# A change to a kernel

A Trainium2 kernel in raw Bass. Each change is traced through the code before it is run; then its result is given, and at the end why.

## The inputs

From the reference program:

~~~python
kernel_name = 'mk_xattn_ffn_d1_seqx_r2_2a8f8b'
~~~

The reference program's inputs, by name, type and shape:

~~~text
x: float32 [32, 256, 512]
ctx_1024: float32 [32, 256, 512]
mask_SxS2_bk0: bool [256, 256]
L0_xattn_wq: float32 [512, 512]
L0_xattn_bq: float32 [512]
L0_xattn_wk: float32 [512, 512]
L0_xattn_bk: float32 [512]
L0_xattn_wv: float32 [512, 512]
L0_xattn_bv: float32 [512]
L0_xattn_wo: float32 [512, 512]
L0_xattn_bo: float32 [512]
L0_ffn_w_gate: float32 [512, 8]
L0_ffn_c_fc: float32 [8, 512, 1536]
L0_ffn_c_proj: float32 [8, 768, 512]
~~~

## The kernel

This version passes the check below. Parts that the changes do not touch are left out, as marked.

~~~python
import concourse.bass as bass
from concourse import mybir
F32 = mybir.dt.float32
F32R = mybir.dt.float32r
BF16 = mybir.dt.bfloat16
I32 = mybir.dt.int32
U32 = mybir.dt.uint32
U8 = mybir.dt.uint8
ALU = mybir.AluOpType
ACT = mybir.ActivationFunctionType
X_AXIS = mybir.AxisListType.X
P = 128
BATCH, SEQ, D = 32, 256, 512
HEADS, DK = 16, 32
TILES = SEQ // P
DC = D // P
HPC = P // DK
TOKENS = BATCH * SEQ
EXPERTS, TOP_K, CAPACITY = 8, 2, 2048
DFF = 3 * D
GATE = DFF // 2
MC = GATE // P
SLOTS = CAPACITY // P
CHUNK = 512
CT = CHUNK // P
GROUPS = P // DK
QUARTERED = 16 * GROUPS * GROUPS
CHUNKS = CAPACITY // CHUNK
AHEAD = 2
PIECE = 2
PIECES = MC // PIECE
LN_EPS = 1e-5
MASKED = 1e9
OVER = float(1 << 20)
SCALE = float(DK) ** -0.5
RING = 8
PASSES = ((0, 0), (0, 1), (1, 0))
HALVES = 2
W_ORDER = (1, 0, 2, 3)
def need(eng, sem, value):
    if isinstance(value, int) and value <= 0:
        return
    eng.wait_ge(sem, value)
def is_step(n, number):
    return isinstance(n, int) and n == number
def settle(eng):
    eng.nop(nofuse=True)
def attention_block(nc, x, ctx_t, mask, w_attn, b_qk, b_v, b_o, w_gate, out, xn2_rows, table):
# ... lines 49 to 52 left out
    with ExitStack() as stack:
        def sb(name, shape, dt=F32):
            return stack.enter_context(nc.sbuf_tensor(name, shape, dt))
        def ps(name, shape):
            return stack.enter_context(nc.psum_tensor(name, shape, F32))
        def sem(name):
            return stack.enter_context(nc.semaphore(name))
# ... lines 60 to 71 left out
        before = sb("before", [P, P], BF16)
# ... lines 73 to 76 left out
        tok_ids = sb("tok_ids", [P, TILES])
# ... lines 78 to 106 left out
        top = sb("top", [P, TILES, 8])
        top_at = sb("top_at", [P, TILES, 8], U32)
        top_id = sb("top_id", [P, TILES, TOP_K])
        chosen = sb("chosen", [P, TILES, TOP_K, EXPERTS])
        member = sb("member", [P, TILES, EXPERTS], BF16)
        members_before = sb("members_before", [P, EXPERTS], BF16)
        fall = sb("fall", [P, TILES, 8])
        weight_exp = sb("weight_exp", [P, TILES, 8])
        weight_sum = sb("weight_sum", [P, TILES])
        weight_inv = sb("weight_inv", [P, TILES])
        over = sb("over", [P, TILES, EXPERTS])
        place = sb("place", [P, TILES, EXPERTS])
        place_k = sb("place_k", [P, TILES, TOP_K, EXPERTS])
        place_f = sb("place_f", [P, TILES, TOP_K])
        place_i = sb("place_i", [P, TILES, TOP_K], I32)
        rec = sb("rec", [P, TILES, TOP_K, 2], I32)
        scores_ps = [ps(f"scores_ps{r}", [P, TILES, SEQ]) for r in range(HPC)]
        attn_ps = ps("attn_ps", [P, 512])
        bank_a = ps("bank_a", [P, 512])
        bank_b = ps("bank_b", [P, 512])
        bank_c = ps("bank_c", [P, 512])
        setup_loaded = sem("setup_loaded")
# ... lines 129 to 184 left out
        fall_ready = sem("fall_ready")
        weight_exped = sem("weight_exped")
        place_full = sem("place_full")
        place_used = sem("place_used")
        place_step = sem("place_step")
        rec_ready = sem("rec_ready")
        rec_stored = sem("rec_stored")
        STEPS = range(-2, BATCH + 3)
        def has(n):
            return 0 <= n < BATCH
        def load_c(eng, b):
            need(eng, ct_split, b * DC)
            settle(eng)
            eng.dma_start(cin[:, :, :], ctx_t[b]).then_inc(c_loaded, 16)
        def load_x(eng, b):
            need(eng, xn_ready, b - 1)
            need(eng, xbo_ready, (b - 1) * TILES)
            settle(eng)
            eng.dma_start(xin[:, b % 2, :, :], x_rows[b]).then_inc(x_loaded[b % 2], 16)
        with nc.Block() as block:
            @block.sync
            def _(sp):
                def load_w(i):
                    sp.dma_start(w_raw[i], w_attn[W_ORDER[i]]).then_inc(w_loaded[i], 16)
                def move(g):
                    need(sp, attended, g - 1)
                    for a in range(GROUPS):
                        settle(sp)
                        sp.wait_ge(turned, g // 2 * GROUPS + a + 1)
                        for j in range(GROUPS):
                            sp.dma_start(probs_m[a * DK:(a + 1) * DK, j, :],
                                         blocks[j * DK:(j + 1) * DK, a, :]).then_inc(moved, 16)
                load_x(sp, 0)
                load_c(sp, 0)
                load_w(0)
                sp.wait_ge(wg_cleared, 1)
                sp.dma_start(wg[:, :, 0:EXPERTS], w_gate).then_inc(setup_loaded, 16)
                sp.dma_start(bias_qk[:, :, :], b_qk).then_inc(setup_loaded, 16)
                sp.dma_start(bias_v[:, :], b_v).then_inc(setup_loaded, 16)
                sp.dma_start(bias_o[:, :], b_o).then_inc(setup_loaded, 16)
                sp.dma_start(mask_u8[:, :, :], mask.rearrange("(t p) k -> p t k", p=P)).then_inc(setup_loaded, 16)
                load_w(1)
                load_w(2)
                sp.wait_ge(pool_const, 8)
                for e in range(EXPERTS):
                    sp.dma_start(table[e * CAPACITY:(e + 1) * CAPACITY, :].rearrange(
                        "(p s) r -> p s r", p=P), default_rec[:, :, :]).then_inc(defaults_stored, 16)
                sp.dma_start(out[TOKENS:TOKENS + P, :], zeros).then_inc(defaults_stored, 16)
                sp.dma_start(xn2_rows[TOKENS:TOKENS + P, :], zeros).then_inc(defaults_stored, 16)
                sp.wait_ge(w_split, 1)
                load_w(3)
                for g in range(0, BATCH * DC, 2):
                    move(g)
                sp.wait_ge(defaults_stored, 16 * (EXPERTS + 2))
                sp.wait_ge(x2_stored, 16 * BATCH)
                sp.wait_ge(xn2_stored, 16 * BATCH)
            @block.gpsimd
            def _(pool):
                nc.gpsimd.memset(wg[:, :, :], 0.0).then_inc(wg_cleared, 1)
                nc.gpsimd.memset(ident[:, :], 0.0).then_inc(pool_const, 1)
                nc.gpsimd.memset(before[:, :], 0.0).then_inc(pool_const, 1)
                nc.gpsimd.memset(zeros, 0.0).then_inc(pool_const, 1)
                nc.gpsimd.iota(default_rec[:, :, 0], pattern=[[0, SLOTS]], base=TOKENS,
                               channel_multiplier=1).then_inc(pool_const, 1)
                nc.gpsimd.iota(default_rec[:, :, 1], pattern=[[0, SLOTS]], base=0,
                               channel_multiplier=0).then_inc(pool_const, 1)
                nc.gpsimd.memset(half_pow[:, :], -0.5).then_inc(pool_const, 1)
                pool.wait_ge(pool_const, 6)
                nc.gpsimd.affine_select(out=ident[:, :], in_=ident[:, :], compare_op=ALU.not_equal, fill=1.0,
# ... lines 254 to 256 left out
                nc.gpsimd.iota(expert_ids[:, :], pattern=[[1, EXPERTS]], base=0, channel_multiplier=0,
                               allow_small_or_imprecise_dtypes=True).then_inc(pool_const, 1)
                nc.gpsimd.iota(list_base[:, :, :], pattern=[[0, TILES], [CAPACITY, EXPERTS]], base=0,
                               channel_multiplier=0, allow_small_or_imprecise_dtypes=True).then_inc(pool_const, 1)
                nc.gpsimd.iota(tok_ids[:, :], pattern=[[P, TILES]], base=0, channel_multiplier=1,
                               allow_small_or_imprecise_dtypes=True).then_inc(pool_const, 1)
                nc.gpsimd.memset(sum_parts[:, :], 0.0).then_inc(sum_parts_ready, 1)
                for c in range(DC):
                    pool.wait_ge(sum_parts_ready, c + 1)
                    nc.gpsimd.affine_select(out=sum_parts[:, :], in_=sum_parts[:, :], compare_op=ALU.not_equal,
                                            fill=1.0, base=-c * DK, pattern=[[-1, EXPERTS]],
                                            channel_multiplier=1).then_inc(sum_parts_ready, 1)
                def records(b, i):
                    t, k = divmod(i, TOP_K)
                    pool.wait_ge(rec_ready, b + 1)
                    settle(pool)
                    nc.gpsimd.indirect_dma_start(
                        out=table[:, :],
                        out_offset=bass.IndirectOffsetOnAxis(ap=place_i[:, t, k:k + 1].bitcast(U32), axis=0),
                        in_=rec[:, t, k, :], in_offset=None, bounds_check=EXPERTS * CAPACITY - 1,
                        oob_is_err=False).then_inc(rec_stored, 16)
                def root(which, b, var_done, chain, rstd_done, used):
                    pool.wait_ge(var_done, b + 1)
                    need(pool, used, b)
                    settle(pool)
                    nc.gpsimd.tensor_scalar(shifted[:, which, :], moments[:, which, :, 1], LN_EPS, 0.0,
                                            ALU.add, ALU.add).then_inc(chain, 1)
                    pool.wait_ge(chain, b + 1)
                    nc.gpsimd.tensor_tensor(rstd[:, which, :], shifted[:, which, :], half_pow[:, :],
                                            ALU.pow).then_inc(rstd_done, 1)
                def split_c(b, c):
                    if c == 0:
                        pool.wait_ge(c_loaded, b * 16 + 16)
                        need(pool, v_full, TILES * (b - 1))
                        settle(pool)
                    nc.gpsimd.tensor_scalar(ct[0][:, b % 2, c, :], cin[:, c, :], 1.0, 1.0, ALU.mult,
                                            ALU.mult).then_inc(ct_hi_done, 1)
                    pool.wait_ge(ct_hi_done, b * DC + c + 1)
# ... lines 295 to 307 left out
                def scale(g):
                    r = g % RING
                    pool.wait_ge(inverted, g + 1)
                    settle(pool)
                    for t in range(TILES):
                        last = nc.gpsimd.tensor_scalar(probs[:, r, t, :], probs[:, r, t, :],
                                                       row_inv[:, r, t:t + 1], 1.0, ALU.mult, ALU.mult)
                    last.then_inc(normed, 1)
                def step(n):
                    if n == -2:
                        root(0, 0, ln1_var, ln1_chain, ln1_rstd, xn_ready)
                    for c in range(DC):
                        g = n * HEADS + c * HPC
                        if c == 1 and has(n - 3):
                            if n == 3:
                                pool.wait_ge(defaults_stored, 16 * (EXPERTS + 2))
                            for i in range(TILES * TOP_K):
                                records(n - 3, i)
                        if c == 2 and has(n + 2):
                            for i in range(DC):
                                split_c(n + 2, i)
                        if c == 3 and has(n):
                            add_bias(n)
                        if has(n):
                            for r in range(2 if c == 3 else 3):
                                scale(g + r)
                        if c == 0 and has(n + 1) and n >= 0:
                            root(0, n + 1, ln1_var, ln1_chain, ln1_rstd, xn_ready)
                        if c == 3 and has(n - 1):
                            root(1, n - 1, ln2_var, ln2_chain, ln2_rstd, xn2_ready)
                        if has(n):
                            for r in range(2 if c == 3 else 3, HPC):
                                scale(g + r)
                for n in STEPS:
                    step(n)
                pool.wait_ge(rec_stored, 16 * TILES * TOP_K * BATCH)
            @block.scalar
            def _(act):
                def weights_hi(i):
                    m = W_ORDER[i]
                    act.wait_ge(w_loaded[i], 16)
                    nc.scalar.activation(w_hi[:, m, :, :], w_raw[i], ACT.Copy,
                                         scale=1.0 if m else -SCALE).then_inc(w_hi_done, 1)
                def x_hi(b, t):
                    if t == 0:
                        need(act, q_full, b * 2)
                    act.wait_ge(xt_full, b * TILES + t + 1)
                    nc.scalar.copy(xt[0][:, :, t * P:(t + 1) * P], bank_a[:, :].rearrange(
                        "p (c i) -> p c i", c=DC)).then_inc(xt_hi_done, 1)
                def x2t_out(b, t):
                    if t == 0:
                        act.wait_ge(x2_stored, b * 16 + 16)
                    act.wait_ge(x2t_full, b * TILES + t + 1)
                    nc.scalar.copy(x2t[:, :, t * P:(t + 1) * P], bank_a[:, :].rearrange(
                        "p (c i) -> p c i", c=DC)).then_inc(x2t_ready, 1)
# ... lines 363 to 372 left out
                def v_out(b, t):
                    act.wait_ge(v_full, b * TILES + t + 1)
                    if t == 0:
                        need(act, attended, (b - 1) * DC)
                    nc.scalar.copy(v[:, b % 2, t, :], (bank_b, bank_c)[t][:, :]).then_inc(v_ready, 1)
                def turned_out(g, r):
                    act.wait_ge(pe_turned, g // 2 * HPC + r + 1)
                    if r == 0:
                        need(act, attended, g - 1)
                    nc.scalar.copy(probs_t[:, r, :, :], scores_ps[r][:, :, :]).then_inc(pe_copied, 1)
                def attn_hi(g):
                    c = g % DC
                    act.wait_ge(attended, g // 2 * 2 + 2)
                    if c == 0:
                        need(act, wo_full, g // DC * TILES)
                    nc.scalar.activation(at[0][:, c, :], attn_ps[:, c % 2 * SEQ:(c % 2 + 1) * SEQ], ACT.Identity,
                                         bias=bias_v[:, c:c + 1]).then_inc(at_hi_done, 1)
                def exponents(g):
                    r = g % RING
                    act.wait_ge(masked, g + 1)
                    for t in range(TILES):
                        last = nc.scalar.activation(probs[:, r, t, :], probs[:, r, t, :],
                                                    ACT.Exp, scale=-1.0, bias=low[:, r, t:t + 1],
                                                    accum_out=row_sum[:, r, t:t + 1])
                    last.then_inc(exped, 1)
                def step(n):
# ... lines 399 to 469 left out
                    if late:
                        act.wait_ge(fall_ready, n - 1)
                        nc.scalar.activation(weight_exp[:, :, :], fall[:, :, :], ACT.Exp).then_inc(weight_exped, 1)
                    if heads:
                        exponents(h + 3 * HPC + 2)
# ... lines 475 to 485 left out
            def _(dve):
                nc.vector.memset(ones[:, :], 1.0).then_inc(dve_const, 1)
                nc.vector.memset(members_before[:, :], 0.0).then_inc(dve_const, 1)
                ROUTE = 16
                def moments_of(which, b, source, chain, var_done):
                    for t in range(TILES):
                        nc.vector.bn_stats(stats[:, which, t, :], source[:, t, :]).then_inc(chain, 1)
                    dve.wait_ge(chain, (b + 1) * TILES)
                    settle(dve)
                    for t in range(TILES):
                        last = nc.vector.bn_aggr(moments[:, which, t, :], stats[:, which, t, :])
                    last.then_inc(var_done, 1)
                def normalise(which, source, dst, done):
                    for t in range(TILES):
                        last = nc.vector.tensor_scalar(dst[:, t, :], source[:, t, :], moments[:, which, t, 0:1],
                                                       rstd[:, which, t:t + 1], ALU.subtract, ALU.mult)
                    last.then_inc(done, 1)
                def normalise_x(b):
                    dve.wait_ge(ln1_rstd, b + 1)
                    need(dve, xt_full, b * TILES)
                    normalise(0, xin[:, b % 2], xn, xn_ready)
                def normalise_x2(b):
                    dve.wait_ge(ln2_rstd, b + 1)
                    need(dve, xn2_stored, b * 16)
                    need(dve, x2t_full, b * TILES)
                    normalise(1, x2, xn2, xn2_ready)
                def moments_x(b):
                    dve.wait_ge(x_loaded[b % 2], 16 * (b // 2 + 1))
                    settle(dve)
                    need(dve, xn_ready, b)
                    moments_of(0, b, xin[:, b % 2], ln1_step, ln1_var)
                def split_w(i):
                    m = W_ORDER[i]
                    dve.wait_ge(w_hi_done, i + 1)
                    nc.vector.scalar_tensor_tensor(w_lo[:, m, :, :], w_raw[i], 1.0 if m else -SCALE,
                                                   w_hi[:, m, :, :].bitcast(F32), ALU.mult,
                                                   ALU.subtract).then_inc(w_split, 1)
                def attn_lo(g):
                    c = g % DC
                    dve.wait_ge(at_hi_done, g // 2 * 2 + 2)
                    nc.vector.scalar_tensor_tensor(
                        at[1][:, c, :], attn_ps[:, c % 2 * SEQ:(c % 2 + 1) * SEQ], bias_v[:, c:c + 1],
                        at[0][:, c, :].bitcast(F32), ALU.add, ALU.subtract).then_inc(at_split, 1)
                def x_lo(b, t):
                    dve.wait_ge(xt_hi_done, b * TILES + t + 1)
                    nc.vector.tensor_tensor(xt[1][:, :, t * P:(t + 1) * P],
                                            bank_a[:, :].rearrange("p (c i) -> p c i", c=DC),
                                            xt[0][:, :, t * P:(t + 1) * P].bitcast(F32),
                                            ALU.subtract).then_inc(xt_split, 1)
# ... lines 535 to 549 left out
                def invert(g):
                    r = g % RING
                    dve.wait_ge(exped, g + 1)
                    nc.vector.reciprocal(row_inv[:, r, :], row_sum[:, r, :]).then_inc(inverted, 1)
                def turn(g, a):
                    dve.wait_ge(normed, (g + 1) * HPC)
                    if a == 0:
                        need(dve, moved, QUARTERED * (g // 2))
                    of = probs[:, g % 2 * HPC:g % 2 * HPC + HPC, :, :].rearrange("p h t k -> p (h t k)").rearrange(
                        "p (b a l) -> p b a l", a=GROUPS, l=DK)
                    nc.vector.transpose(blocks[:, a, :].rearrange("p (b l) -> p b l", l=DK),
                                        of[:, :, a, :]).then_inc(turned, 1)
                def x2_out(b, t):
                    dve.wait_ge(wo_full, b * TILES + t + 1)
                    if t == 0:
                        dve.wait_ge(xbo_ready, (b + 1) * TILES)
                        need(dve, logits_full, b)
                    nc.vector.tensor_tensor(x2[:, t, :], (bank_b, bank_c)[t][:, :], x_bo[:, t, :],
                                            ALU.add).then_inc(x2_ready, 1)
                def moments_x2(b):
                    dve.wait_ge(x2_ready, (b + 1) * TILES)
                    settle(dve)
                    need(dve, xn2_ready, b)
                    moments_of(1, b, x2, ln2_step, ln2_var)
                def logits_out(b):
                    dve.wait_ge(logits_full, b + 1)
                    need(dve, route_step, b * ROUTE)
                    nc.vector.tensor_copy(logits[:, :, :], bank_a[:, 0:TILES * EXPERTS].rearrange(
                        "p (t e) -> p t e", e=EXPERTS)).then_inc(logits_copied, 1)
                def route(b):
# ... lines 580 to 593 left out
                    dve.wait_ge(route_step, base + 4)
                    nc.vector.tensor_copy(top_id[:, :, :], top_at[:, :, 0:TOP_K]).then_inc(route_step, 1)
                    dve.wait_ge(route_step, base + 5)
                    for k in range(TOP_K):
# ... lines 598 to 605 left out
                def place_out(b):
                    dve.wait_ge(place_full, b + 1)
                    need(dve, rec_ready, b)
                    places = bank_a[:, 0:TILES * EXPERTS].rearrange("p (t e) -> p t e", e=EXPERTS)
                    nc.vector.tensor_scalar(over[:, :, :], places, float(CAPACITY), OVER, ALU.is_ge,
                                            ALU.mult).then_inc(route_step, 1)
                    nc.vector.tensor_tensor(place[:, :, :], places, list_base[:, :, :],
                                            ALU.add).then_inc(place_used, 1)
                def record(b):
                    base = b * ROUTE + 8
                    dve.wait_ge(weight_exped, b + 1)
                    nc.vector.tensor_reduce(weight_sum[:, :], weight_exp[:, :, :], X_AXIS,
                                            ALU.add).then_inc(route_step, 1)
                    dve.wait_ge(place_used, b + 1)
# ... lines 620 to 623 left out
                    dve.wait_ge(route_step, base + 2)
                    for k in range(TOP_K):
                        last = nc.vector.tensor_tensor(place_k[:, :, k, :], chosen[:, :, k, :], place[:, :, :],
                                                       ALU.mult)
                    last.then_inc(place_step, 1)
                    dve.wait_ge(route_step, base + 3)
                    need(dve, rec_stored, b * 16 * TILES * TOP_K)
                    nc.vector.tensor_tensor(rec[:, :, :, 1].bitcast(F32), weight_exp[:, :, 0:TOP_K],
                                            weight_inv[:, :, None].to_broadcast([P, TILES, TOP_K]),
                                            ALU.mult).then_inc(route_step, 1)
                    dve.wait_ge(place_step, b * 2 + 1)
                    nc.vector.tensor_reduce(place_f[:, :, :], place_k[:, :, :, :], X_AXIS,
                                            ALU.add).then_inc(place_step, 1)
                    nc.vector.tensor_copy(rec[:, :, :, 0], tok_ids[:, :, None].to_broadcast(
                        [P, TILES, TOP_K])).then_inc(route_step, 1)
                    dve.wait_ge(place_step, b * 2 + 2)
                    dve.wait_ge(route_step, base + 5)
                    nc.vector.tensor_copy(place_i[:, :, :], place_f[:, :, :]).then_inc(rec_ready, 1)
                    nc.vector.tensor_scalar(tok_ids[:, :], tok_ids[:, :], float(SEQ), None,
                                            ALU.add).then_inc(route_step, 1)
                    for t in range(TILES):
                        if t:
                            dve.wait_ge(route_step, base + 7)
                        nc.vector.tensor_tensor(members_before[:, :], members_before[:, :], member[:, t, :],
                                                ALU.add).then_inc(route_step, 1)
                def step(n):
                    heads, proj, tail, late = has(n), has(n + 1), has(n - 1), has(n - 2)
                    if n == -2:
# ... lines 652 to 657 left out
                        nc.vector.tensor_copy(mask_add[:, :, :], mask_u8[:, :, :]).then_inc(dve_const, 1)
                        nc.vector.tensor_scalar(bias_qk[:, 0, :], bias_qk[:, 0, :], -SCALE, None, ALU.mult).then_inc(dve_const, 1)
                        dve.wait_ge(dve_const, 4)
                        nc.vector.tensor_reduce(row_any[:, :], mask_add[:, :, :], X_AXIS, ALU.max).then_inc(dve_const, 1)
# ... lines 662 to 667 left out
                    def scores(g):
                        for r in range(HPC):
                            mask_scores(g * HPC + r)
                            if r >= 2:
                                invert(g * HPC + r - 2)
# ... lines 673 to 735 left out
            def _(pe):
                pe.wait_ge(pool_const, 11)
                def transposed(source, t, done):
                    for c in range(DC):
                        last = nc.tensor.transpose(bank_a[:, c * P:(c + 1) * P], source[:, t, c * P:(c + 1) * P],
                                                   ident[:, :])
                    last.then_inc(done, 1)
                def x_turn(b, t):
                    pe.wait_ge(xn_ready, b + 1)
                    if t:
                        pe.wait_ge(xt_split, b * TILES + 1)
                    else:
                        need(pe, logits_copied, b - 2)
                        need(pe, xt_split, b * TILES)
                    transposed(xn, t, xt_full)
                def x2_turn(b, t):
                    pe.wait_ge(xn2_ready, b + 1)
                    if t:
                        pe.wait_ge(x2t_ready, b * TILES + 1)
                    else:
                        need(pe, place_used, b)
                        if b == 0:
                            pe.wait_ge(xt_split, 3 * TILES)
                    transposed(xn2, t, x2t_full)
# ... lines 760 to 769 left out
                def columns(bank, i, m, matrix, rhs):
                    first = True
                    for c in range(DC):
                        for a, b in PASSES:
                            last = nc.tensor.matmul(bank[:, i * SEQ:(i + 1) * SEQ],
                                                    w_parts[a][:, matrix, c, m * P:(m + 1) * P], rhs[b][:, c, :],
                                                    start=first, stop=(c == DC - 1 and (a, b) == PASSES[-1]))
                            first = False
                    return last
                def rows(bank, matrix, lhs, t, done, half, split=None, base=0):
                    chunks = range(half * DC // HALVES, (half + 1) * DC // HALVES)
                    first = half == 0
# ... lines 782 to 847 left out
                def values(b, t, half):
                    if half == 0:
                        if b == 0:
                            pe.wait_ge(w_split, 3)
                        if t == 0:
                            pe.wait_ge(ct_split, (b + 1) * DC)
                        pe.wait_ge(q_ready, b * DC + 2 * t + 2)
                    rows((bank_b, bank_c)[t], 2, [part[:, b % 2] for part in ct], t, v_full, half)
# ... lines 856 to 866 left out
                def gate(b):
                    if b == 0:
                        pe.wait_ge(setup_loaded, 80)
                        pe.wait_ge(dve_const, 6)
                    pe.wait_ge(x2t_ready, (b + 1) * TILES)
                    for c in range(DC):
                        last = nc.tensor.matmul(bank_a[c * DK:(c + 1) * DK, 0:SEQ], wg[:, c, :],
                                                x2t[:, c, :], start=True, stop=True)
                    last.then_inc(gate_full, 1)
# ... lines 876 to 963 left out
def expert_block(nc, c_fc, c_proj, out, xn2_rows, table):
    from contextlib import ExitStack
    with ExitStack() as stack:
        def sb(name, shape, dt=F32):
            return stack.enter_context(nc.sbuf_tensor(name, shape, dt))
        def ps(name, shape):
            return stack.enter_context(nc.psum_tensor(name, shape, F32))
        def sem(name):
            return stack.enter_context(nc.semaphore(name))
# ... lines 973 to 976 left out
        lists = sb("lists", [P, EXPERTS, SLOTS, 2], I32)
        gather_ids = sb("gather_ids", [P, SLOTS, 2], I32)
        recs = sb("recs", [P, SLOTS, 2], I32)
        xg = sb("xg", [P, 2, CT, D])
# ... lines 981 to 999 left out
        pj_split = sem("pj_split")
        ids_ready = sem("ids_ready")
        recs_ready = sem("recs_ready")
        gathered = [sem(f"gathered{i}") for i in range(2)]
        quartered = sem("quartered")
        ident_ready = sem("ident_ready")
        first_ordered = [sem(f"first_ordered{i}") for i in range(2)]
        first_turned = sem("first_turned")
        x_turned_done = sem("x_turned_done")
        xt_hi_done = sem("xe_hi_done")
        xt_split = sem("xe_split")
        up_done = sem("up_done")
        silu_done = sem("silu_done")
# ... lines 1013 to 1016 left out
        y_ready = sem("y_ready")
        added = sem("added")
        def experts(eng, expert):
            expert(0, False)
            with eng.Fori(1, EXPERTS - 1) as e:
                expert(e, False)
            expert(EXPERTS - 1, True)
        with nc.Block() as block:
            @block.sync
            def _(sp):
                sp.dma_start(lists[:, :, :, :], table.rearrange("(e p s) r -> p e s r", p=P, s=SLOTS)).then_inc(
                    lists_loaded, 16)
                def load_fc(e, j):
                    cols = slice(j * PIECE * P, (j + 1) * PIECE * P)
                    sp.dma_start(fc_raw[:, :, cols], c_fc[e].rearrange(
                        "p c (h i) -> p (c h) i", h=2)[:, :, cols]).then_inc(fc_loaded[j], 16)
                def quarter(q):
                    e, i = divmod(q, CHUNKS)
                    sp.wait_ge(gathered[i % 2], e * (8 * CT * CHUNKS) + 16 * CT * (i // 2 + 1))
                    need(sp, x_turned_done, (q - 1) * DC)
                    if is_step(q, 1):
                        sp.wait_ge(first_turned, DC)
                    settle(sp)
                    for j in range(GROUPS):
                        for a in range(GROUPS):
                            sp.dma_start(x_quarters[a * DK:(a + 1) * DK, :, j, :],
                                         xg[j * DK:(j + 1) * DK, i % 2, :, a * P:(a + 1) * P]).then_inc(quartered, 16)
                load_fc(0, 0)
                sp.wait_ge(gathered[0], 16 * CT)
                settle(sp)
                for j in range(1, PIECES):
                    load_fc(0, j)
                sp.dma_start(pj_raw[:, :, :], c_proj[0]).then_inc(pj_loaded, 16)
                for q in range(EXPERTS * CHUNKS - 1):
                    quarter(q + 1)
                    e, i = divmod(q, CHUNKS)
                    if e + 1 < EXPERTS:
                        if i < PIECES:
                            sp.wait_ge(fc_split, (e + 1) * MC)
                        else:
                            sp.wait_ge(pj_split, (e + 1) * MC)
                        sp.wait_ge(up_done, q * MC + MC // 2)
                        settle(sp)
                        if i < PIECES:
                            load_fc(e + 1, i)
                        else:
                            sp.dma_start(pj_raw[:, :, :], c_proj[e + 1]).then_inc(pj_loaded, 16)
            @block.gpsimd
            def _(pool):
                nc.gpsimd.memset(ident, 0.0).then_inc(ident_ready, 1)
                pool.wait_ge(ident_ready, 1)
                nc.gpsimd.affine_select(out=ident, in_=ident, compare_op=ALU.not_equal, fill=1.0,
                                        base=0, pattern=[[-1, P]], channel_multiplier=1).then_inc(ident_ready, 1)
                pool.wait_ge(lists_loaded, 16)
                def gather(q, e, i):
                    par = i % 2
                    rows = slice(i * CT, (i + 1) * CT)
                    if is_step(e, 0):
                        pass
                    elif i // 2:
                        pool.wait_ge(gathered[par], e * (8 * CT * CHUNKS))
                    else:
                        pool.wait_ge(gathered[par], e * (8 * CT * CHUNKS) - 16 * CT)
                    nc.gpsimd.tensor_copy(gather_ids[:, rows, :], lists[:, e, rows, :]).then_inc(ids_ready, 1)
                    pool.wait_ge(ids_ready, q + 1)
                    if is_step(q, 2):
                        pool.wait_ge(first_turned, DC)
                    need(pool, quartered, (q - 2) * QUARTERED)
                    settle(pool)
                    for t in range(CT):
                        nc.gpsimd.indirect_dma_start(
                            out=xg[:, par, t, :], out_offset=None, in_=xn2_rows[:, :],
                            in_offset=bass.IndirectOffsetOnAxis(
                                ap=gather_ids[:, i * CT + t, 0:1].bitcast(U32), axis=0)).then_inc(gathered[par], 16)
                gather(0, 0, 0)
                gather(1, 0, 1)
                def expert(e, final):
                    for i in range(CHUNKS):
                        q = e * CHUNKS + i
                        if i < CHUNKS - AHEAD:
                            gather(q + AHEAD, e, i + AHEAD)
                        elif not final:
                            gather(q + AHEAD, e + 1, i + AHEAD - CHUNKS)
                        if i == 0:
                            need(pool, added, e * (16 * SLOTS))
                            settle(pool)
                            nc.gpsimd.tensor_copy(recs[:, :, :], lists[:, e, :, :]).then_inc(recs_ready, 1)
                            pool.wait_ge(recs_ready, e + 1)
                            settle(pool)
                        for t in range(CT):
                            need(pool, y_ready, q * CT + t + 1)
                            settle(pool)
                            need(pool, added, q * (16 * CT) + 16 * t)
                            settle(pool)
                            nc.gpsimd.indirect_dma_start(
                                out=out[:, :],
                                out_offset=bass.IndirectOffsetOnAxis(
                                    ap=recs[:, i * CT + t, 0:1].bitcast(U32), axis=0),
                                in_=y[:, t, :], in_offset=None, compute_op=ALU.add).then_inc(added, 16)
                experts(pool, expert)
                need(pool, added, 16 * EXPERTS * SLOTS)
            @block.scalar
            def _(act):
                def fc_hi(e, m):
                    act.wait_ge(fc_loaded[m // PIECE], e * 16 + 16)
                    need(act, up_done, e * (CHUNKS * MC) + (m + 1 - MC))
                    cols = slice(m * P, (m + 1) * P)
                    nc.scalar.copy(fc[0][:, :, cols], fc_raw[:, :, cols]).then_inc(fc_hi_done, 1)
                def pj_hi(e, k):
                    act.wait_ge(pj_loaded, e * 16 + 16)
                    need(act, down_done, e * SLOTS)
                    nc.scalar.copy(pj[0][:, k, :], pj_raw[:, k, :]).then_inc(pj_hi_done, 1)
                def turn(q, par, c):
                    need(act, up_done, (q - 1) * MC)
                    act.wait_ge(x_turned_done, (q - 1) * DC + c + 1)
                    nc.scalar.copy(xt[0][:, par, c, :], x_turned[:, :]).then_inc(xt_hi_done, 1)
                def first_order(t):
                    act.wait_ge(gathered[0], 16 * CT)
                    nc.scalar.copy(x_first[:, t], xg[:, 0, t, :].rearrange("p (a c l) -> p c a l", c=DC, l=DK)).then_inc(
                        first_ordered[0], 1)
                def first_turn(c):
                    act.wait_ge(first_turned, c + 1)
                    nc.scalar.copy(xt[0][:, 0, c, :], first_ps[c][:, :]).then_inc(xt_hi_done, 1)
                fc_hi(0, 0)
                for t in range(0, CT, 2):
                    first_order(t)
                for c in range(DC):
                    first_turn(c)
                for m in range(1, MC):
                    fc_hi(0, m)
                def expert(e, final):
                    for i in range(CHUNKS):
                        q = e * CHUNKS + i
                        for m in range(MC):
                            if m >= MC - DC and (i < CHUNKS - 1 or not final):
                                turn(q + 1, (i + 1) % 2, m - (MC - DC))
                            need(act, up_done, q * MC + m + 1)
                            need(act, gated, q * MC + m - 1)
                            nc.scalar.activation(act_part[:, m % 2, :], a_ps[m % 2][:, :],
                                                 ACT.Silu).then_inc(silu_done, 1)
                            need(act, gated, q * MC + m + 1)
                            need(act, down_done, q * CT)
                            nc.scalar.copy(ht[0][:, m, :], hidden[:, m % 2, :]).then_inc(ht_hi_done, 1)
                            if i == 0:
                                pj_hi(e, m)
                        for t in range(CT):
                            if i == CHUNKS - 1 and not final and t < MC // 2:
                                fc_hi(e + 1, 2 * t)
                                fc_hi(e + 1, 2 * t + 1)
                            need(act, down_done, q * CT + t + 1)
                            need(act, added, q * (16 * CT))
                            act.wait_ge(recs_ready, e + 1)
                            nc.scalar.activation(y[:, t, :], y_ps[t % 2][:, :], ACT.Copy,
                                                 scale=recs[:, i * CT + t, 1:2].bitcast(F32)).then_inc(y_ready, 1)
                experts(act, expert)
            @block.vector
            def _(dve):
                def low(dst, source, hi, done):
                    nc.vector.tensor_tensor(dst, source, hi.bitcast(F32), ALU.subtract).then_inc(done, 1)
                def fc_lo(e, m):
                    dve.wait_ge(fc_hi_done, e * MC + m + 1)
                    cols = slice(m * P, (m + 1) * P)
                    low(fc[1][:, :, cols], fc_raw[:, :, cols], fc[0][:, :, cols], fc_split)
                def turn(q, par, c):
                    if c == 0:
                        dve.wait_ge(quartered, q * QUARTERED)
                    dve.wait_ge(xt_split, q * DC + c)
                    nc.vector.transpose(x_turned[:, :].rearrange("p (g l) -> p g l", l=DK),
                                        x_quarters[:, :, :, c * DK:(c + 1) * DK].rearrange(
                                            "p t j l -> p (t j) l")).then_inc(x_turned_done, 1)
                def turn_lo(q, par, c):
                    dve.wait_ge(xt_hi_done, q * DC + c + 1)
                    low(xt[1][:, par, c, :], x_turned[:, :], xt[0][:, par, c, :], xt_split)
                def first_order(t):
                    dve.wait_ge(gathered[0], 16 * CT)
                    nc.vector.tensor_copy(x_first[:, t], xg[:, 0, t, :].rearrange(
                        "p (a c l) -> p c a l", c=DC, l=DK)).then_inc(first_ordered[1], 1)
                def first_lo(c):
                    dve.wait_ge(xt_hi_done, c + 1)
                    low(xt[1][:, 0, c, :], first_ps[c][:, :], xt[0][:, 0, c, :], xt_split)
                fc_lo(0, 0)
                for t in range(1, CT, 2):
                    first_order(t)
                for c in range(DC):
                    first_lo(c)
                for m in range(1, MC):
                    fc_lo(0, m)
                def expert(e, final):
                    for i in range(CHUNKS):
                        q = e * CHUNKS + i
                        for m in range(MC):
                            if m >= MC - DC and (i < CHUNKS - 1 or not final):
                                turn(q + 1, (i + 1) % 2, m - (MC - DC))
                            dve.wait_ge(silu_done, q * MC + m + 1)
                            nc.vector.tensor_tensor(hidden[:, m % 2, :], act_part[:, m % 2, :], g_ps[m % 2][:, :],
                                                    ALU.mult).then_inc(gated, 1)
                            dve.wait_ge(ht_hi_done, q * MC + m + 1)
                            low(ht[1][:, m, :], hidden[:, m % 2, :], ht[0][:, m, :], ht_split)
                            if i == 0:
                                dve.wait_ge(pj_hi_done, e * MC + m + 1)
                                low(pj[1][:, m, :], pj_raw[:, m, :], pj[0][:, m, :], pj_split)
                            if m >= MC - DC and (i < CHUNKS - 1 or not final):
                                turn_lo(q + 1, (i + 1) % 2, m - (MC - DC))
                        if i == CHUNKS - 1 and not final:
                            for m in range(MC):
                                fc_lo(e + 1, m)
                experts(dve, expert)
            @block.tensor
            def _(pe):
                pe.wait_ge(ident_ready, 2)
                for c in range(DC):
                    for t in range(CT):
                        pe.wait_ge(first_ordered[t % 2], t // 2 + 1)
                        last = nc.tensor.transpose(first_ps[c][:, t * P:(t + 1) * P], x_quarters[:, t, c, :], ident)
                    last.then_inc(first_turned, 1)
                def expert(e, final):
                    for i in range(CHUNKS):
                        q = e * CHUNKS + i
                        need(pe, xt_split, q * DC + DC)
                        for m in range(MC):
                            if i == 0:
                                pe.wait_ge(fc_split, e * MC + m + 1)
                            need(pe, gated, q * MC + m - 1)
                            for bank, half in ((a_ps[m % 2], 0), (g_ps[m % 2], 1)):
                                first = True
                                for c in range(DC):
                                    for a, b in PASSES:
                                        last = nc.tensor.matmul(bank[:, :],
                                                                fc[a][:, c * 2 + half, m * P:(m + 1) * P],
                                                                xt[b][:, i % 2, c, :], start=first,
                                                                stop=(c == DC - 1 and (a, b) == PASSES[-1]))
                                        first = False
                            last.then_inc(up_done, 1)
                        for t in range(CT):
                            need(pe, y_ready, q * CT + t - 1)
                            first = True
                            for m in range(MC):
                                if t == 0:
                                    pe.wait_ge(ht_split, q * MC + m + 1)
                                    if i == 0:
                                        pe.wait_ge(pj_split, e * MC + m + 1)
                                for a, b in PASSES:
                                    last = nc.tensor.matmul(y_ps[t % 2][:, :], ht[a][:, m, t * P:(t + 1) * P],
                                                            pj[b][:, m, :], start=first,
                                                            stop=(m == MC - 1 and (a, b) == PASSES[-1]))
                                    first = False
                            last.then_inc(down_done, 1)
                experts(pe, expert)
def build(nc, x, ctx_t, mask, w_attn, b_qk, b_v, b_o, w_gate, c_fc, c_proj, out):
    xn2_rows = nc.dram_tensor("xn2_rows", [TOKENS + P, D], F32, kind="Internal").ap()
    table = nc.dram_tensor("table", [EXPERTS * CAPACITY, 2], I32, kind="Internal").ap()
    attention_block(nc, x, ctx_t, mask, w_attn, b_qk, b_v, b_o, w_gate, out, xn2_rows, table)
    expert_block(nc, c_fc, c_proj, out, xn2_rows, table)
def kernel(**inputs):
# ... lines 1271 to 1273 left out
    def rows_to_partitions(a, chunks):
        a = a.reshape(a.shape[:-2] + (chunks, P, a.shape[-1]))
        return np.ascontiguousarray(np.swapaxes(a, -3, -2))
# ... lines 1277 to 1293 left out
    args = [nc.dram_tensor(f"in_{n}", a.shape, mybir.dt.from_np(a.dtype), kind="ExternalInput").ap()
            for n, a in arrays.items()]
    out = nc.dram_tensor("out", [TOKENS + P, D], F32, kind="ExternalOutput").ap()
# ... lines 1297 to 1300 left out
~~~

## The check

Each version is built for the chip and then run in the instruction-level simulator with its race detector on. The run must end, and the outputs must be finite and agree with the reference within bounds. A version can fail by a data race, a semaphore race, a deadlock, NaN or inf, wrong values, a read of memory that it has not written, or a refusal by the build. The simulator fills memory that was never written with NaN and refuses most reads of bytes that still belong to an earlier tile. The race detector takes semaphore waits and drains, with what follows from them, as order. Queue order serves between TensorE's matmuls and transposes, except in the row-tile case below; on another engine it does not order a compute instruction's write after an earlier compute instruction's read, whatever the distance. It also counts as data races, when nothing orders them, two engines on one PSUM bank and 32-partition quadrant, reads included; two matmuls from different row tiles of one tiling mode into one bank and quadrant; and two Pool instructions in which different Q7 cores both read or both write the same 16 partitions, the cores being counted from each operand's start partition. A wait on an engine's compute instruction covers its earlier compute instructions. Most reads of SBUF or PSUM bytes last written under another tensor's name are refused, padding included.

## Change 1, to the kernel above

~~~diff
--- before.py
+++ after.py
@@ -118,8 +118,8 @@
         place = sb("place", [P, TILES, EXPERTS])
         place_k = sb("place_k", [P, TILES, TOP_K, EXPERTS])
         place_f = sb("place_f", [P, TILES, TOP_K])
-        place_i = sb("place_i", [P, TILES, TOP_K], I32)
-        rec = sb("rec", [P, TILES, TOP_K, 2], I32)
+        place_i = sb("place_i", [P, 2, TILES, TOP_K], I32)
+        rec = sb("rec", [P, 2, TILES, TOP_K, 2], I32)
         scores_ps = [ps(f"scores_ps{r}", [P, TILES, SEQ]) for r in range(HPC)]
         attn_ps = ps("attn_ps", [P, 512])
         bank_a = ps("bank_a", [P, 512])
@@ -188,7 +188,7 @@
         place_used = sem("place_used")
         place_step = sem("place_step")
         rec_ready = sem("rec_ready")
-        rec_stored = sem("rec_stored")
+        rec_stored = [sem(f"rec_stored{i}") for i in range(2)]
         STEPS = range(-2, BATCH + 3)
         def has(n):
             return 0 <= n < BATCH
@@ -272,9 +272,9 @@
                     settle(pool)
                     nc.gpsimd.indirect_dma_start(
                         out=table[:, :],
-                        out_offset=bass.IndirectOffsetOnAxis(ap=place_i[:, t, k:k + 1].bitcast(U32), axis=0),
-                        in_=rec[:, t, k, :], in_offset=None, bounds_check=EXPERTS * CAPACITY - 1,
-                        oob_is_err=False).then_inc(rec_stored, 16)
+                        out_offset=bass.IndirectOffsetOnAxis(ap=place_i[:, b % 2, t, k:k + 1].bitcast(U32), axis=0),
+                        in_=rec[:, b % 2, t, k, :], in_offset=None, bounds_check=EXPERTS * CAPACITY - 1,
+                        oob_is_err=False).then_inc(rec_stored[b % 2], 16)
                 def root(which, b, var_done, chain, rstd_done, used):
                     pool.wait_ge(var_done, b + 1)
                     need(pool, used, b)
@@ -340,7 +340,8 @@
                                 scale(g + r)
                 for n in STEPS:
                     step(n)
-                pool.wait_ge(rec_stored, 16 * TILES * TOP_K * BATCH)
+                for i in range(2):
+                    pool.wait_ge(rec_stored[i], 16 * TILES * TOP_K * BATCH // 2)
             @block.scalar
             def _(act):
                 def weights_hi(i):
@@ -627,18 +628,18 @@
                                                        ALU.mult)
                     last.then_inc(place_step, 1)
                     dve.wait_ge(route_step, base + 3)
-                    need(dve, rec_stored, b * 16 * TILES * TOP_K)
-                    nc.vector.tensor_tensor(rec[:, :, :, 1].bitcast(F32), weight_exp[:, :, 0:TOP_K],
+                    need(dve, rec_stored[b % 2], b // 2 * 16 * TILES * TOP_K)
+                    nc.vector.tensor_tensor(rec[:, b % 2, :, :, 1].bitcast(F32), weight_exp[:, :, 0:TOP_K],
                                             weight_inv[:, :, None].to_broadcast([P, TILES, TOP_K]),
                                             ALU.mult).then_inc(route_step, 1)
                     dve.wait_ge(place_step, b * 2 + 1)
                     nc.vector.tensor_reduce(place_f[:, :, :], place_k[:, :, :, :], X_AXIS,
                                             ALU.add).then_inc(place_step, 1)
-                    nc.vector.tensor_copy(rec[:, :, :, 0], tok_ids[:, :, None].to_broadcast(
+                    nc.vector.tensor_copy(rec[:, b % 2, :, :, 0], tok_ids[:, :, None].to_broadcast(
                         [P, TILES, TOP_K])).then_inc(route_step, 1)
                     dve.wait_ge(place_step, b * 2 + 2)
                     dve.wait_ge(route_step, base + 5)
-                    nc.vector.tensor_copy(place_i[:, :, :], place_f[:, :, :]).then_inc(rec_ready, 1)
+                    nc.vector.tensor_copy(place_i[:, b % 2, :, :], place_f[:, :, :]).then_inc(rec_ready, 1)
                     nc.vector.tensor_scalar(tok_ids[:, :], tok_ids[:, :], float(SEQ), None,
                                             ALU.add).then_inc(route_step, 1)
                     for t in range(TILES):
@@ -1003,6 +1004,7 @@
         gathered = [sem(f"gathered{i}") for i in range(2)]
         quartered = sem("quartered")
         ident_ready = sem("ident_ready")
+        first_rows = [sem(f"first_rows{t}") for t in range(CT)]
         first_ordered = [sem(f"first_ordered{i}") for i in range(2)]
         first_turned = sem("first_turned")
         x_turned_done = sem("x_turned_done")
@@ -1032,7 +1034,7 @@
                         "p c (h i) -> p (c h) i", h=2)[:, :, cols]).then_inc(fc_loaded[j], 16)
                 def quarter(q):
                     e, i = divmod(q, CHUNKS)
-                    sp.wait_ge(gathered[i % 2], e * (8 * CT * CHUNKS) + 16 * CT * (i // 2 + 1))
+                    sp.wait_ge(gathered[i % 2], e * (8 * CT * CHUNKS) + 16 * CT * (i // 2 + i % 2))
                     need(sp, x_turned_done, (q - 1) * DC)
                     if is_step(q, 1):
                         sp.wait_ge(first_turned, DC)
@@ -1042,7 +1044,8 @@
                             sp.dma_start(x_quarters[a * DK:(a + 1) * DK, :, j, :],
                                          xg[j * DK:(j + 1) * DK, i % 2, :, a * P:(a + 1) * P]).then_inc(quartered, 16)
                 load_fc(0, 0)
-                sp.wait_ge(gathered[0], 16 * CT)
+                for t in range(CT):
+                    sp.wait_ge(first_rows[t], 16)
                 settle(sp)
                 for j in range(1, PIECES):
                     load_fc(0, j)
@@ -1071,14 +1074,22 @@
                 def gather(q, e, i):
                     par = i % 2
                     rows = slice(i * CT, (i + 1) * CT)
+                    if is_step(q, 0):
+                        for t in range(CT):
+                            nc.gpsimd.indirect_dma_start(
+                                out=xg[:, 0, t, :], out_offset=None, in_=xn2_rows[:, :],
+                                in_offset=bass.IndirectOffsetOnAxis(
+                                    ap=lists[:, 0, t, 0:1].bitcast(U32), axis=0)).then_inc(first_rows[t], 16)
+                        return
                     if is_step(e, 0):
                         pass
-                    elif i // 2:
-                        pool.wait_ge(gathered[par], e * (8 * CT * CHUNKS))
+                    elif is_step(e, 1) and i == 0:
+                        for t in range(CT):
+                            pool.wait_ge(first_rows[t], 16)
                     else:
-                        pool.wait_ge(gathered[par], e * (8 * CT * CHUNKS) - 16 * CT)
+                        pool.wait_ge(gathered[par], e * (8 * CT * CHUNKS) - 16 * CT * (2 - i // 2 - par))
                     nc.gpsimd.tensor_copy(gather_ids[:, rows, :], lists[:, e, rows, :]).then_inc(ids_ready, 1)
-                    pool.wait_ge(ids_ready, q + 1)
+                    pool.wait_ge(ids_ready, q)
                     if is_step(q, 2):
                         pool.wait_ge(first_turned, DC)
                     need(pool, quartered, (q - 2) * QUARTERED)
@@ -1106,8 +1117,9 @@
                         for t in range(CT):
                             need(pool, y_ready, q * CT + t + 1)
                             settle(pool)
-                            need(pool, added, q * (16 * CT) + 16 * t)
-                            settle(pool)
+                            if t == 0:
+                                need(pool, added, q * (16 * CT))
+                                settle(pool)
                             nc.gpsimd.indirect_dma_start(
                                 out=out[:, :],
                                 out_offset=bass.IndirectOffsetOnAxis(
@@ -1131,7 +1143,7 @@
                     act.wait_ge(x_turned_done, (q - 1) * DC + c + 1)
                     nc.scalar.copy(xt[0][:, par, c, :], x_turned[:, :]).then_inc(xt_hi_done, 1)
                 def first_order(t):
-                    act.wait_ge(gathered[0], 16 * CT)
+                    act.wait_ge(first_rows[t], 16)
                     nc.scalar.copy(x_first[:, t], xg[:, 0, t, :].rearrange("p (a c l) -> p c a l", c=DC, l=DK)).then_inc(
                         first_ordered[0], 1)
                 def first_turn(c):
@@ -1188,7 +1200,7 @@
                     dve.wait_ge(xt_hi_done, q * DC + c + 1)
                     low(xt[1][:, par, c, :], x_turned[:, :], xt[0][:, par, c, :], xt_split)
                 def first_order(t):
-                    dve.wait_ge(gathered[0], 16 * CT)
+                    dve.wait_ge(first_rows[t], 16)
                     nc.vector.tensor_copy(x_first[:, t], xg[:, 0, t, :].rearrange(
                         "p (a c l) -> p c a l", c=DC, l=DK)).then_inc(first_ordered[1], 1)
                 def first_lo(c):
@@ -1224,11 +1236,12 @@
             @block.tensor
             def _(pe):
                 pe.wait_ge(ident_ready, 2)
-                for c in range(DC):
-                    for t in range(CT):
-                        pe.wait_ge(first_ordered[t % 2], t // 2 + 1)
+                for t in range(CT):
+                    pe.wait_ge(first_ordered[t % 2], t // 2 + 1)
+                    for c in range(DC):
                         last = nc.tensor.transpose(first_ps[c][:, t * P:(t + 1) * P], x_quarters[:, t, c, :], ident)
-                    last.then_inc(first_turned, 1)
+                        if t == CT - 1:
+                            last.then_inc(first_turned, 1)
                 def expert(e, final):
                     for i in range(CHUNKS):
                         q = e * CHUNKS + i
~~~

### Trace

1. Hunks in order.
 - `place_i` and `rec` gain a parity dimension of 2, and `rec_stored` becomes two semaphores.
 - `records` reads slot `b % 2` and increments `rec_stored[b % 2]`. The final Pool wait is now two waits.
 - `record` waits on the parity semaphore and writes the parity slots.
 - New semaphores `first_rows[0..3]`.
 - `quarter`: a new target on `gathered`. SP waits on `first_rows` before the later `load_fc` calls.
 - `gather`: q = 0 reads `lists` directly and returns. The other waits and `ids_ready` counts shift.
 - Scatter: the wait on `added` is kept only for t = 0.
 - `first_order` on both engines waits on `first_rows[t]`.
 - TensorE: the first transposes are looped t-outer, c-inner.

2. Are the `rec` slots reused safely? One batch issues TILES*TOP_K = 4 DMAs, which is 64. b = 0 and b = 1 need 0. b = 2 needs `rec_stored[0]` >= 64, all of batch 0. b = 31 needs `rec_stored[1]` >= 15*64 = 960, batches 1 to 29. Batch b's DMAs follow `rec_ready` b + 1, which follows that wait, so no later increment of the same parity can fill the count. Each final wait is 16*4*32//2 = 1024 = 16 batches*64.

3. Are all new slot bytes written before they are read? `rec[..., 1]`, `rec[..., 0]` and `place_i` are all written in slot `b % 2`. The last one carries `rec_ready`, behind `dve.wait_ge(route_step, base + 5)`, which covers both halves of `rec`. The `place_i` write also comes after the parity wait. `tok_ids` and `place_f` are touched only by VectorE in the printed lines. Batches b and b + 1 may now store to `table` at once, but their places are distinct and over-capacity places are dropped by `bounds_check`. Parts of `record` are left out.

4. Does q = 0 read `lists` too early? `pool.wait_ge(lists_loaded, 16)` precedes `gather(0, 0, 0)`, and nothing writes `lists` later. The offset operand is one 4-byte column, 128 partitions, as `gather_ids` was. `ids_ready` reaches 1 at q = 1, and the wait is `q` = 1. At q = 4 it is 4. Counts agree.

5. `gathered[0]` loses 64 from chunk 0. Per expert each parity adds 8*4*4 = 128.
 - `quarter`: q = 1 (i = 1) waits 64*(0+1) = 64 on parity 1. q = 2 waits 64*1 = 64 on parity 0, the first gather there. q = 3 waits 128 on parity 1. q = 4 waits 128 on parity 0, after chunks 2 and 4. q = 28 waits 7*128 = 896, and chunks 2, 4, ..., 28 are 14*64 = 896. All match.

6. `gather` waits for e >= 1, protecting `gather_ids` rows i.
 - e = 1, i = 0 is called from `expert(0, False)` with integers, so `is_step(e, 1)` holds and `first_rows` is waited on. Rows 0 to 3 of `gather_ids` had no earlier reader.
 - e = 1, i = 1: 128 - 64 = 64, chunk 1. i = 2: 128 - 64 = 64, chunk 2. i = 3: 128, chunk 3.
 - e = 2, i = 0 (from the loop): 256 - 128 = 128, chunks 2 and 4.
 Could an outstanding same-parity gather meet such a wait? Gather q - 2 was issued after `quartered` reached (q - 4)*256, and quarter q - 4 itself waited for gather q - 4. The awaited total was therefore complete before the newer increments began. For q = 2 the guard on `xg` is `first_turned` >= 4.

7. First chunk. ACT orders t = 0 and 2, VectorE orders t = 1 and 3, each behind its own 16. TensorE waits `first_ordered[0]` >= 1, `[1]` >= 1, `[0]` >= 2, `[1]` >= 2. At t = 3 the four transposes increment `first_turned` to 1..4, so count c + 1 means `first_ps[c]` is whole. ACT reads bank c while TensorE writes only later c; the declaration of `first_ps` is left out, but the old loop overlapped the same way. The fp32 transposes accumulate nothing, so interleaving regions is harmless. `first_turned` = 4 follows every `first_order`, so gather 2 overwrites `xg` safely.

8. SP waits on four `first_rows`, then `settle`. The Pool gathers do not depend on `load_fc(0, 1)`, so no cycle forms.

9. Scatter. Formerly each DMA waited `added` >= q*64 + 16*t, so every accumulate had landed before the next. Now t = 0 waits q*64, and t = 1, 2, 3 wait only on `y_ready` q*4 + t + 1. `y` itself is safe: ACT rewrites it for chunk q + 1 only at `added` >= (q + 1)*64. The `added` counts are full totals at each wait, so no semaphore race.

10. Can two accumulates of one chunk name the same row of `out`? Real tokens occur once in an expert's list, so those rows are distinct. Unfilled slots hold the default record: `iota(default_rec[:, :, 0], pattern=[[0, SLOTS]], base=TOKENS, channel_multiplier=1)`, that is TOKENS + p for all 16 slots of partition p. The list row is p*16 + s, so an expert with at most 2046 tokens leaves p = 127, s = 14 and s = 15 at TOKENS + 127. Both lie in chunk i = 3, at t = 2 and t = 3.

11. Does an underfilled expert exist? There are 8192*2 = 16384 choices over 8 experts, mean exactly 2048 = CAPACITY. Any imbalance worth the name leaves an expert at 2046 or fewer, and chunk 3 of that expert then sends two accumulating DMAs to `out[TOKENS + 127]`.

12. Does anything order those two? `y_ready` counts ACT's writes of `y`, not the first DMA's landing. The common Pool queue does not help: the Trainium skill's DMA page, on accumulating DMAs, says the destination is read and later written with nothing holding the bytes, even from the same ring, and requires the earlier semaphore. The values would survive, since the default weight is 0 and the added numbers are zero. The read-modify-write pair on one DRAM row remains unordered.

13. Could the detector not see it? `records` already runs four unordered indirect plain stores, but to distinct rows, so that does not show that repeated rows are excused. If rows were taken coarsely for an accumulate, the overlap would be wider still. Only a detector that skips indirect accumulates would leave this clean.

14. Weighing: the re-counted semaphores, parity slots and transpose order close. The open fault is the dropped per-t wait on `added`, met at the first underfilled expert's last chunk. The forecast is a data race in DRAM on the padding rows of `out`, with some doubt over how indirect destinations are tracked.

Verdict before the run: it fails with a data race (chance of passing: 35 in 100).

### Result

The version failed with a data race.

~~~text
RaceCondition: Single-core race (core 0)
READ(out) without proper synchronization with prior op WRITE(out) that updates added to 16, but this READ only waited on added >= 0. Both are SDMA packets (numbered per (queue, engine) ring, over the whole run, in the order their producers registered them): prior is packet #140 on SWDGE queue 0 (qPoolDynamic) engine 9; current is packet #141 on SWDGE queue 0 (qPoolDynamic) engine 9: same ring (engine 9), but no packet from #140 up to (not including) #141 carries DMB, and a bit on the later packet itself orders nothing before it. Remedy: DMB on the earlier packet (or one between them) if the pr [cut]
Prior Instruction I-28032 :  PL DMACopy out=[dt.float32@out_set:[[512, 8320], [1, 512]]] in=[dt.float32@y_set:[[2048, 128], [1, 512]], dt.uint32@recs_set:[[32, 128], [1, 1]], R[Pool_last_index_28030]] queue=qPoolDynamic mode=Copy oob_is_err=True cce_op=AluOpType.add single_packet=False ant_dge_precooked=False  update:S[added]+=16
Current Instruction I-28037 :  PL DMACopy out=[dt.float32@out_set:[[512, 8320], [1, 512]]] in=[dt.float32@y_set+512:[[2048, 128], [1, 512]], dt.uint32@recs_set+2:[[32, 128], [1, 1]], R[Pool_last_index_28035]] queue=qPoolDynamic mode=Copy oob_is_err=True cce_op=AluOpType.add single_packet=False ant_dge_precooked=False  update:S[added]+=16
~~~

## Trying a fix

Step 12 names the fault: accumulates left unordered by the dropped wait on `added`. The message shows it already at q = 0, t = 0 and 1 (`y_set`, `y_set+512`), packets #140 and #141: `added` becomes 16, awaited 0. Each t must again wait `q * 64 + 16 * t`.

~~~diff
--- before.py
+++ after.py
@@ -1118,7 +1118,6 @@
                             need(pool, y_ready, q * CT + t + 1)
                             settle(pool)
-                            if t == 0:
-                                need(pool, added, q * (16 * CT))
-                                settle(pool)
+                            need(pool, added, q * (16 * CT) + 16 * t)
+                            settle(pool)
                             nc.gpsimd.indirect_dma_start(
                                 out=out[:, :],
~~~

With `added` awaited at q*64 + 16*t, each accumulate starts after all earlier ones have landed, across chunks too, and no later increment can fill the count. The slots, `first_rows`, the new gather targets and the transpose order stay. The wait is the one the passing kernel had, so it adds no cycle. The remaining risk is a second fault in the later gathers, hidden by the early stop; the recounted totals of `gathered` and `ids_ready` speak against one. Chance of passing: 92 in 100.

The patched version passed the check.

The run confirms that the restored wait clears the check (not run on a chip). It cures the fault and takes back the scatter hunk, giving up the overlap of a chunk's accumulates; the other hunks stay, none tested alone. "Each t must again wait" is too strong for hardware: two stores need order there only where they can name the same row. Whether this pair does was not shown.

## Why change 1 failed

An accumulating store reads its destination row and writes it later, so a second one that may name that row needs the first one's completion, here by a wait on its semaphore. The Trainium skill's DMA page says so. Before the change the per-t wait supplied that.

On a chip the hazard exists wherever two accumulates in flight name the same row; that this run had such a pair is not shown. By the code, padding records carry weight 0 and gather zero rows, so a lost addition loses zero; value harm is unlikely (not run).

The trace in hindsight. The forecast was right. Steps 9 and 12 decided it.

Step 14 is false on the place: "met at the first underfilled expert's last chunk". The reported pair is t = 0 and t = 1 of chunk 0. `out` is printed whole, so which row overlapped is not shown. A shared padding row there needs list places 16p and 16p + 1 empty, for p = 127 at most 2032 tokens; a coarse view of `out` is the other possibility.

Step 3 is false: "`tok_ids` and `place_f` are touched only by VectorE in the printed lines". `nc.gpsimd.iota(tok_ids[:, :]` writes `tok_ids` on Pool at setup.

Step 11 guessed the expert loads, and the distinct real rows of step 10 rest on left-out routing. The result settles step 13's doubt: indirect accumulates are tracked. The patched version's pass supports the conclusions of steps 2 to 8 in the simulator.

To carry over. When a change thins the completion waits between an accumulating DMA, direct or indirect, and another access to the same tensor, check whether the two can now be in flight on the same bytes, padding records included. A shared queue or ring does not order two accumulates on the same bytes.
